# A change to a kernel

A Trainium2 kernel in raw Bass. Each change is traced through the code before it is run; then its result is given, and at the end why.

## The inputs

The reference program's inputs, by name, type and shape:

~~~text
L0_attn_x: float32 [8, 1024, 256]
L0_attn_Wq: float32 [256, 128]
L0_attn_Wk: float32 [256, 128]
L0_attn_Wv: float32 [256, 256]
L0_attn_Wg: float32 [256, 256]
L0_attn_Wgk1: float32 [256, 16]
L0_attn_Wgk2: float32 [16, 128]
L0_attn_bgk2: float32 [128]
L0_attn_Wout: float32 [256, 256]
L0_attn_rms_w: float32 [64]
L0_ffn_ln1_w: float32 [256]
L0_ffn_ln2_w: float32 [256]
L0_ffn_wq: float32 [256, 256]
L0_ffn_wk: float32 [256, 256]
L0_ffn_wv: float32 [256, 256]
L0_ffn_wo: float32 [256, 256]
L0_ffn_gate_w: float32 [8, 256]
L0_ffn_w1: float32 [8, 512, 256]
L0_ffn_w2: float32 [8, 256, 512]
L0_ffn_w3: float32 [8, 512, 256]
~~~

## The kernel

This version passes the check below. Parts that the changes do not touch are left out, as marked.

~~~python
from contextlib import ExitStack
import concourse.bass as bass
from concourse import mybir
def stage_semaphore(nc, stage, name):
    sem = nc.alloc_semaphore(name)
    stage.semaphores.append(sem)
    return sem
class Stage(ExitStack):
    def __init__(self, nc):
        super().__init__()
        self.nc, self.semaphores = nc, []
    def __exit__(self, *error):
# ... lines 13 to 17 left out
def gla_and_projections(nc, ctx, x, Wq, Wk, Wv, Wg, Wgk1, Wgk2, bgk2, Wout, rms_w,
                        ln1_w, wq, wk, wv, x1_d, norm, qk_d, v_d, pair0, n_batches=8):
    P, D, T = 128, 256, 4
    HT = P * T
    C = 32
# ... lines 23 to 25 left out
    f32, f32r = mybir.dt.float32, mybir.dt.float32r
    ALU, ACT, AX = mybir.AluOpType, mybir.ActivationFunctionType, mybir.AxisListType
    def sb(name, shape, dt=f32):
        return ctx.enter_context(nc.sbuf_tensor("a_" + name, shape, dt))
# ... lines 30 to 64 left out
    hi, lo = sb("hi", [P, 4, HT], f32r), sb("lo", [P, 4, HT], f32r)
    front_raw = hi[:].bitcast(f32).rearrange("p j t -> p (j t)")[:, 0:2 * 896].rearrange("p (k n) -> p k n", k=2)
    w_raw = lo[:].bitcast(f32).rearrange("p j t -> p (j t)")[:, 0:6 * D].rearrange("p (j k d) -> p j k d", j=3, k=2)
# ... lines 68 to 71 left out
    names = ("gk_in", "front_in", "w_in", "w_hi", "consts0", "consts", "filled", "zero", "wT_ps", "wT_hi", "wT_done", "gk_ps", "gk1T_done", "raw_done", "front_hi", "front_done",
# ... lines 73 to 77 left out
             "qk2_ps", "hi_done", "lo_done", "v2_ps", "v_done", "st_x1", "st_q", "st_k", "pairs_set", "pair0_in", "pair1_in", "first_ps", "first_red")
# ... lines 79 to 88 left out
    def _(sp):
        two = lambda w: w.rearrange("(k p) n -> p k n", p=P)
        sp.dma_start(xin[:, 0], x_v[0]).then_inc(s["x_in0"], 16)
        for dst, src in ((Wgk1_s[:], two(Wgk1)), (Wgk2_s[:], Wgk2), (bgk_s[:], bgk2.rearrange("(p o) -> p o", o=1))):
            sp.dma_start(dst, src).then_inc(s["gk_in"], 16)
        for dst, src in ((front_raw[:, :, 128:256], two(Wq)), (front_raw[:, :, 256:384], two(Wk)),
                         (front_raw[:, :, 384:640], two(Wv)), (front_raw[:, :, 640:896], two(Wg))):
# ... lines 96 to 98 left out
        for dst, src in ((w_raw[:, 0], two(wq)), (w_raw[:, 1], two(wk)), (w_raw[:, 2], two(wv)), (Wout_s[:], two(Wout)),
# ... lines 100 to 103 left out
        def store_projection(h, which, done):
            if not 0 <= h < N:
                return
            sp.wait_ge(s["lo_done"], 4 * h + 2 * which + 2)
            for part, buf in ((0, hi), (1, lo)):
                sp.dma_start(qk_v[which, part, h // 2, :, :, (h % 2) * HT:(h % 2 + 1) * HT],
                             buf[:, 2 * which:2 * which + 2, :].bitcast(f32)).then_inc(s[done], 16)
# ... lines 111 to 146 left out
    def _(act):
# ... lines 148 to 230 left out
        def rounded(h, j):
# ... lines 232 to 236 left out
            A.copy(hi[:, j], p_g[:, j]).then_inc(s["hi_done"], 1)
# ... lines 238 to 273 left out
    def _(dve):
        V_ = nc.vector
# ... lines 276 to 292 left out
        def normalise(f):
# ... lines 294 to 296 left out
            for t in range(T):
                last = V_.tensor_scalar(xn[:, t], xin[:, f % 3, t], mv[:, t, 0:1], rstd[:, t:t + 1], ALU.subtract, ALU.mult)
# ... lines 299 to 309 left out
        def gated_outputs(h, part):
# ... lines 311 to 314 left out
            V_.tensor_tensor(o_s[:, 2 * part:2 * part + 2].rearrange("p t d -> p (t d)"), p_g[:, part],
                             G[h % 2][:, 2 * part:2 * part + 2].rearrange("p t d -> p (t d)"), ALU.mult).then_inc(s["oG_done"], 1)
        def gate_minimum(f):
# ... lines 318 to 320 left out
            V_.tensor_scalar(zm[:], p_f[:, 2, :], bgk_s[:, 0:1], 0.0, ALU.add, ALU.min).then_inc(s["zm_done"], 1)
        def outputs(h, part):
# ... lines 323 to 327 left out
            V_.tensor_tensor(ov, ov, rs[:, 8 * part:8 * part + 8].rearrange("p (a o) -> p a o", o=1).to_broadcast([P, 2 * H, DV]), ALU.mult).then_inc(s["og_done"], 1)
        def gates(f):
# ... lines 330 to 335 left out
            V_.tensor_scalar(zm[:], zm[:], 1.0 / 16.0, -3.0, ALU.mult, ALU.max).then_inc(s["g1"], 1)
        def running_sums(f):
# ... lines 338 to 340 left out
            V_.tensor_tensor_scan(cum[:], keep[:], zm[:], 0.0, ALU.mult, ALU.add).then_inc(s["cum_done"], 1)
            dve.wait_ge(s["cum_done"], f + 1)
            cc = cum[:].rearrange("p (c j) -> p c j", j=C)
            V_.tensor_tensor(tail[:].rearrange("p (c j) -> p c j", j=C),
                             cc[:, :, C - 1:C].to_broadcast([P, NC, C]), cc, ALU.subtract).then_inc(s["tail_done"], 1)
            V_.tensor_tensor(rel[:].rearrange("p (c j) -> p c j", j=C), cc,
                             cc[:, :, C // 2 - 1:C // 2].to_broadcast([P, NC, C]), ALU.subtract).then_inc(s["rel_done"], 1)
        def layer_sum(h):
# ... lines 349 to 353 left out
            V_.tensor_tensor(x1[:], p_g[:, 0:2].rearrange("p a (e c) -> p (a e) c", e=2), xin[:, h % 3], ALU.add).then_inc(s["x1_done"], 1)
# ... lines 355 to 362 left out
        def decayed(f):
# ... lines 364 to 368 left out
            V_.tensor_tensor(kt[:], k_s[:], e_out[:], ALU.mult)
            V_.tensor_tensor(qt[:], q_s[:], e_in[:], ALU.mult).then_inc(s["qtkt"], 1)
        def attention_input(h):
# ... lines 372 to 374 left out
            for t in range(T):
                V_.tensor_scalar(xr[:, t], x1[:, t], mvb[:, t, 0:1], roots[:, 1, t:t + 1], ALU.subtract, ALU.mult).then_inc(s["xr_done"], 1)
# ... lines 377 to 384 left out
        def attention_input_low(h):
            if not 0 <= h < N:
                return
            for k in range(2):
                dve.wait_ge(s["xrT_done"], 2 * h + (k + 1))
                V_.scalar_tensor_tensor(xrTl[:, k], p_g[:, 2 + k], ln1w_s[:, k:k + 1], xrT[:, k].bitcast(f32), ALU.mult, ALU.subtract).then_inc(s["xrTl_done"], 1)
        def layer_norm(h):
# ... lines 392 to 395 left out
            V_.scalar_tensor_tensor(norm[:, h * T:(h + 1) * T, 1], mvb[:, :, 0], -1.0, roots[:, 0], ALU.mult, ALU.mult)
        def states(f):
# ... lines 398 to 408 left out
            for c in range(NC):
# ... lines 410 to 413 left out
                V_.scalar_tensor_tensor(S[:, c + 1], S[:, c], decay[:, c:c + 1], p_f[:, c % 4, (c // 4) * DV:(c // 4 + 1) * DV],
                                        ALU.mult, ALU.add).then_inc(s["S_step"], 1)
        def rests(h, parts):
            if not 0 <= h < N:
                return
            for j in parts:
                dve.wait_ge(s["hi_done"], 4 * h + j + 1)
                V_.tensor_tensor(lo[:, j], p_g[:, j], hi[:, j].bitcast(f32), ALU.subtract).then_inc(s["lo_done"], 1)
# ... lines 422 to 427 left out
        def weights(j):
            dve.wait_ge(s["wT_ps"], j + 1)
# ... lines 430 to 486 left out
    def _(pool):
# ... lines 488 to 492 left out
        g.affine_select(out=ident[:], in_=ident[:], compare_op=ALU.not_equal, fill=1.0, base=0, pattern=[[-1, P]], channel_multiplier=1)
        m4 = mask.rearrange("p (t c j) -> p t c j", c=4, j=C)
        g.affine_select(out=m4, in_=m4, compare_op=ALU.is_ge, fill=0.0, base=0, pattern=[[0, T], [-C, 4], [0, C]], channel_multiplier=1).then_inc(s["zero"], 1)
        pool.wait_ge(s["zero"], 2)
        g.affine_select(out=m4, in_=m4, compare_op=ALU.is_ge, fill=0.0, base=0, pattern=[[0, T], [C, 4], [1, C]], channel_multiplier=-1).then_inc(s["consts0"], 1)
        def front_root(f):
# ... lines 499 to 501 left out
            g.tensor_scalar(rstd[:], mv[:, :, 1], EPS, None, ALU.add).then_inc(s["rstd_eps"], 1)
            pool.wait_ge(s["rstd_eps"], f + 1)
            g.tensor_tensor(rstd[:], rstd[:], mhalf[:, 0:T], ALU.pow).then_inc(s["rstd_done"], 1)
        def output_roots(h, part):
# ... lines 506 to 509 left out
            g.tensor_scalar(rs[:, at], ss[:, at], EPS, None, ALU.add).then_inc(s["rs_eps"], 1)
            pool.wait_ge(s["rs_eps"], 2 * h + part + 1)
            g.tensor_tensor(rs[:, at], rs[:, at], mhalf[:, at], ALU.pow).then_inc(s["rs_done"], 1)
        def key_tails(f):
# ... lines 514 to 517 left out
            g.tensor_tensor(kh[:], k_s[:], e_tail[:], ALU.mult).then_inc(s["kh_done"], 1)
        def input_roots(h):
# ... lines 520 to 522 left out
            g.tensor_scalar(roots[:, 1], mvb[:, :, 1], 1.0 + EPS, EPS * EPS, ALU.mult, ALU.add).then_inc(s["roots_eps"], 1)
            pool.wait_ge(s["roots_eps"], 2 * h + 1)
            g.tensor_tensor(roots[:, 1], roots[:, 1], mhalf[:, 0:T], ALU.pow).then_inc(s["roots_done"], 1)
            g.tensor_scalar(roots[:, 0], mvb[:, :, 1], EPS, None, ALU.add).then_inc(s["roots_eps"], 1)
            pool.wait_ge(s["roots_eps"], 2 * h + 2)
            g.tensor_tensor(roots[:, 0], roots[:, 0], mhalf[:, 0:T], ALU.pow).then_inc(s["root0_done"], 1)
        def queries(f):
# ... lines 530 to 533 left out
            g.tensor_tensor(qh[:], q_s[:], e_cum[:], ALU.mult).then_inc(s["qh_done"], 1)
# ... lines 535 to 552 left out
    def _(pe):
# ... lines 554 to 563 left out
        def weights(j):
# ... lines 565 to 571 left out
            last.then_inc(s["wT_ps"], 1)
# ... lines 573 to 757 left out
class FirstPairs:
    def __init__(self, nc, ctx):
        f32, f32r = mybir.dt.float32, mybir.dt.float32r
# ... lines 761 to 769 left out
def softmax_attention(nc, ctx, qk_d, v_d, o_d, rd_d, x1_d, wo, gate_w, ln2_w, pair0, ahead, n_batches=8):
    P, N, KT = 128, 1024, 8
    R = 64
    RING = 4
# ... lines 774 to 778 left out
    f32, f32r = mybir.dt.float32, mybir.dt.float32r
    ALU, ACT, AX = mybir.AluOpType, mybir.ActivationFunctionType, mybir.AxisListType
    SCALE = 0.25
    def sb(name, shape, dt=f32):
        return ctx.enter_context(nc.sbuf_tensor("b_" + name, shape, dt))
    def sem(name):
        return stage_semaphore(nc, ctx, "b_" + name)
    qst = [*pair0.qst, *(sb(f"qst{r}", [P, N], f32r) for r in range(2, RING))]
    kst = [*pair0.kst, *(sb(f"kst{r}", [P, N], f32r) for r in range(2, RING))]
    vst = [*pair0.vst, *(sb(f"vst{r}", [P, KT, 2, 32]) for r in range(2, RING))]
# ... lines 789 to 802 left out
    names = ("tiles_set", "zrow_set", "ident0", "id", "m_ps", "m_red", "hi_done", "hl_done", "mT_ps",
             "e_ps", "e_done", "pv_done", "oT_done", "o_stored", "o_free", "ahead_w", "ahead_o", "ahead_id0", "ahead_id", "ahead_n", "ahead_k", "ahead_f", "den_in", "den_rec", "den_hi", "den_done", "den_out",
             *(f"q_in{r}" for r in range(RING)), *(f"m_in{r}" for r in range(RING)), "start")
# ... lines 806 to 821 left out
    def pairs(eng, body):
        for pair in range(PAIRS):
            body(pair, pair // RING, pair % RING, pair < PAIRS - 1, pair < PAIRS - 2, pair < PAIRS - 3)
    block = ctx.enter_context(nc.Block())
    @block.sync
    def _(sp):
        def load(pair, r):
            for h in range(2):
# ... lines 830 to 836 left out
                if pair >= RING:
# ... lines 838 to 862 left out
        def body(pair, i, r, more1, more, more3):
            if more3:
# ... lines 865 to 871 left out
                load(pair + 3, (r + 3) % RING)
            if more1:
                maxima((r + 1) % 2, (r + 1) % RING, pair * SLOTS + (NEG_AT + 4))
# ... lines 875 to 917 left out
    def _(pool):
# ... lines 919 to 921 left out
        g.affine_select(out=ident[:], in_=ident[:], compare_op=ALU.not_equal, fill=1.0, base=0, pattern=[[-1, P]], channel_multiplier=1).then_inc(s["id"], 1)
        def split(pair, half):
# ... lines 924 to 926 left out
            g.tensor_copy(hl[:, :, 0], mxq[half][:]).then_inc(s["hi_done"], 1)
            pool.wait_ge(s["hi_done"], pair + 1)
            g.tensor_tensor(hl[:, :, 1], mxq[half][:], hl[:, :, 0].bitcast(f32), ALU.subtract).then_inc(s["hl_done"], 1)
        split(0, 0)
        g.memset(vst[RING - 1][:], 1.0)
        g.memset(probs[BUFS - 2][:], 1.0)
        g.memset(probs[BUFS - 1][:], 1.0).then_inc(s["start"], 1)
        for r in range(2, RING):
# ... lines 935 to 938 left out
        g.iota(head_i[:], [[1, 16], [0, 16]], base=0, channel_multiplier=-1).then_inc(s["ahead_n"], 1)
        pool.wait_ge(s["ahead_id0"], 1)
        g.affine_select(out=ahead.ident[:], in_=ahead.ident[:], compare_op=ALU.not_equal, fill=1.0, base=0, pattern=[[-1, P]], channel_multiplier=1).then_inc(s["ahead_id"], 1)
# ... lines 942 to 954 left out
    def _(dve):
        V_ = nc.vector
# ... lines 957 to 976 left out
        V_.tensor_scalar(ahead.heads[:].rearrange("p k c -> p (k c)"), head[:], 0.0, None, ALU.is_equal).then_inc(s["ahead_f"], 1)
# ... lines 978 to 985 left out
    def _(pe):
# ... lines 987 to 1003 left out
        def values(step, part):
# ... lines 1005 to 1010 left out
            for h in range(2):
                for a in range(2):
                    last = mm(p_o[32 * (2 * h + a):32 * (2 * h + a) + 32, at:at + 256], vst[step // KT % RING][:, step % KT, h, :],
# ... lines 1014 to 1016 left out
        def max_next(half):
            pair, r = half // 32, half // 32 % RING
            if half % 32 == 0:
                loaded(r, pair // RING)
# ... lines 1021 to 1025 left out
        for part in range(2):
            for g in range(4):
                mm(p_o[32 * g:32 * g + 32, part * 256:part * 256 + 256], vst[RING - 1][:, 0, 0, :], probs[BUFS - 2][:, 0:256], start=(part == 0), stop=False, skip_group_check=True)
# ... lines 1029 to 1060 left out
class ProjectionTiles:
    def __init__(self, nc, ctx, ident):
        P, D, HT = 128, 256, 512
        f32, f32r = mybir.dt.float32, mybir.dt.float32r
        def sb(name, shape, dt=f32):
            return ctx.enter_context(nc.sbuf_tensor("c_" + name, shape, dt))
# ... lines 1067 to 1077 left out
class RowTiles:
    def __init__(self, nc, ctx):
        P, T, D, f32 = 128, 4, 256, mybir.dt.float32
        self.xg0 = ctx.enter_context(nc.sbuf_tensor("xg0", [P, T, D + 2], f32, side="right"))
        self.stored0 = nc.alloc_semaphore("xg_st0")
def output_projection_and_gate(nc, ctx, ahead, rows, o_d, rd_d, x1_d, norm, out_d, xg_d, ones_r, lower_r, slots, counts, w1, w3, w2, raw, n_batches=8):
    P, D, T, NE = 128, 256, 4, 8
    HT = P * T
    EPS = 1e-5
    f32, f32r = mybir.dt.float32, mybir.dt.float32r
    ALU, ACT, AX = mybir.AluOpType, mybir.ActivationFunctionType, mybir.AxisListType
    def sb(name, shape, dt=f32):
        return ctx.enter_context(nc.sbuf_tensor("c_" + name, shape, dt))
# ... lines 1091 to 1097 left out
    base, xg = [sb(f"base{r}", [P, T, D]) for r in range(2)], [rows.xg0, *(sb(f"xg{r}", [P, T, D + 2]) for r in range(1, 3))]
    sq, ms, r_s = sb("sq", [P, D]), sb("ms", [P, T]), sb("r_s", [P, T])
    lg, top, tidx = sb("lg", [P, T, NE]), sb("top", [P, T, 8]), sb("tidx", [P, T, 8], mybir.dt.uint32)
    NT = 2 * n_batches * T
    REGION = NT * P
    C = 2 * T
    i32 = mybir.dt.int32
    whole, lower = sb("whole", [P, P]), sb("lower", [P, P])
    expert_i, expert = sb("expert_i", [P, NE], i32), sb("expert", [P, NE])
    within = sb("within", [P, NE, C + 1])
    chosen = sb("chosen", [P, T, 2])
    hot, cum = [sb(f"hot{r}", [P, NE, C + 1], f32r) for r in range(2)], [sb(f"cum{r}", [P, NE, C + 1], f32r) for r in range(2)]
# ... lines 1110 to 1114 left out
    names = ("lower_done", "iota_done", "start_done", "raw_in", "chosen_done", "hot_done", "cum_done", "slot_ps", "where_done", "slot_done", "wT_ps", "wT_done", "in0", "in1", "sums_in", "sums_rec", "sums_hi", "sums_done", "sums_out", "rd_ps",  "oin0", "oin1", "rd0", "rd1", "in_free", "oT_done", "h_ps", "h_done", "y_done", "ms_done", "ms_eps",
# ... lines 1116 to 1128 left out
    def _(sp):
# ... lines 1130 to 1149 left out
        for j, src in enumerate((w1[0].rearrange("(a p) d -> p a d", p=P), w3[0].rearrange("(a p) d -> p a d", p=P), w2[0].rearrange("(a p) i -> p a i", p=P))):
            sp.dma_start(raw[j].rearrange("p (a d) -> p a d", a=src.shape[1]), src).then_inc(s["raw_in"], 16)
        sp.wait_ge(s["raw_in"], 48)
    @block.gpsimd
    def _(pool):
# ... lines 1155 to 1158 left out
        g.iota(expert_i[:], [[1, NE]], base=0, channel_multiplier=0).then_inc(s["iota_done"], 1)
        pool.wait_ge(s["iota_done"], 1)
        g.memset(within[:, :, 0], 0.0)
        g.affine_select(out=lower[:], in_=lower[:], compare_op=ALU.is_gt, fill=0.0, base=0, pattern=[[1, P]], channel_multiplier=-1).then_inc(s["lower_done"], 1)
        def body(n, half, b, b_next, before, after):
            pool.wait_ge(s["ms_done"], n * T + (T + 1))
            g.tensor_scalar(r_s[:], ms[:], EPS, None, ALU.add).then_inc(s["ms_eps"], 1)
# ... lines 1166 to 1169 left out
    def _(act):
# ... lines 1171 to 1174 left out
        def store_base(n, half):
            act.wait_ge(s["base_done"], n + 1)
            act.dma_start(base_v[n], base[half][:]).then_inc(s[f"st{half}"], 16)
# ... lines 1178 to 1220 left out
    def _(dve):
        V_ = nc.vector
        for n, c in (("in_free", 2), ("ms_done", 1)):
            dve.sem_inc(s[n], c)
        def normalised(n, half, b, before):
# ... lines 1226 to 1230 left out
            V_.tensor_tensor(oT[half][:], oin[half][:], p1[:], ALU.mult).then_inc(s["oT_done"], 1)
        V_.memset(whole[:], 1.0)
        normalised(0, 0, 0, False)
        dve.wait_ge(s["wT_ps"], 1)
# ... lines 1235 to 1258 left out
        def count(n):
# ... lines 1260 to 1265 left out
            V_.tensor_tensor(hot[r][:, :, 1:], chosen[:].rearrange("p t (k o) -> p o (t k)", o=1).to_broadcast([P, NE, C]),
                             expert[:].rearrange("p (e o) -> p e o", o=1).to_broadcast([P, NE, C]), ALU.is_equal).then_inc(s["hot_done"], 1)
            dve.wait_ge(s["hot_done"], 2 * n + 2)
            V_.tensor_tensor_scan(cum[r][:].rearrange("p e c -> p (e c)"), within[:].rearrange("p e c -> p (e c)"), hot[r][:].bitcast(f32).rearrange("p e c -> p (e c)"), 0.0, ALU.mult, ALU.add).then_inc(s["cum_done"], 1)
            dve.wait_ge(s["cum_done"], n + 1)
            if n + 1 < N:
                V_.tensor_copy(hot[1 - r][:, :, 0], cum[r][:, :, C].bitcast(f32)).then_inc(s["hot_done"], 1)
            else:
                V_.tensor_copy(counts[:], cum[r][:, :, C].bitcast(f32)).then_inc(s["hot_done"], 1)
        def place(n):
            r = n % 2
            dve.wait_ge(s["slot_ps"], n + 1)
            V_.tensor_tensor(where[:], p5[:], hot[r][:, :, 1:].bitcast(f32), ALU.mult).then_inc(s["where_done"], 1)
            dve.wait_ge(s["where_done"], n + 1)
            V_.reduce_sum(slots[:, n * C:(n + 1) * C], where[:].rearrange("p e c -> p c e"), AX.X).then_inc(s["slot_done"], 1)
        def shares(n):
            dve.wait_ge(s["ed_done"], n + 1)
            V_.tensor_scalar(den[:], ed[:], 1.0, None, ALU.add).then_inc(s["den_done"], 1)
# ... lines 1284 to 1286 left out
            V_.tensor_tensor(xg[n % 3][:, :, D + 1], ed[:], xg[n % 3][:, :, D], ALU.mult).then_inc(s["share_done"], 1)
# ... lines 1288 to 1292 left out
        V_.tensor_scalar(hot[0][:, :, 0], expert[:], float(REGION // P), None, ALU.mult).then_inc(s["start_done"], 1)
        dve.sem_inc(s["hot_done"], 1)
        def body(n, half, b, b_next, before, after):
# ... lines 1296 to 1302 left out
            for a in range(2):
                V_.tensor_tensor(h[:, 2 * a:2 * a + 2], p2[:, a].rearrange("p (e c) -> p e c", e=2), y[:, 2 * a:2 * a + 2], ALU.add).then_inc(s["h_done"], 1)
# ... lines 1305 to 1307 left out
            V_.tensor_tensor(base[half][:], h[:], x1[half][:], ALU.add).then_inc(s["base_done"], 1)
# ... lines 1309 to 1319 left out
            for t in range(T):
                i = V_.tensor_scalar(xg[n % 3][:, t, 0:D], h[:, t], r_s[:, t:t + 1], None, ALU.mult)
            i.then_inc(s["xg_done"], 1)
        halves(dve, body)
        place(N - 2)
        choose(N - 1)
        count(N - 1)
        place(N - 1)
        shares(N - 1)
    @block.tensor
    def _(pe):
        mm, tr = nc.tensor.matmul, nc.tensor.transpose
        def spread(n, half, b):
            if b > 0:
                pe.wait_ge(s[f"rd{half}"], b * 32)
            if n > 0:
                pe.wait_ge(s["oT_done"], n)
            for k in range(2):
                i = mm(p1[:, k, :], heads[:, k], rd[half][:], start=True, stop=True)
            i.then_inc(s["rd_ps"], 1)
        spread(0, 0, 0)
        for k in range(2):
            for m in range(2):
                tr(p2[:, 0, k * D + m * P:k * D + (m + 1) * P], wo_raw[:, m, k * P:(k + 1) * P], ident[:])
            i = tr(p2[:, 1, k * NE:(k + 1) * NE], gw_raw[:, k * P:(k + 1) * P], ident[0:NE, 0:NE])
        i.then_inc(s["wT_ps"], 1)
        spread(1, 1, 0)
        pe.wait_ge(s["wT_done"], 1)
        def router_transposes(n, half):
            pe.wait_ge(s["xg_done"], n + 1)
            for t in range(T):
                for k in range(2):
                    i = tr(p3[:, k, t * P:(t + 1) * P], xg[n % 3][:, t, k * P:(k + 1) * P], ident[:])
            i.then_inc(s["xgT_ps"], 1)
        def router(n):
            for k in range(2):
                pe.wait_ge(s["xgT_done"], 2 * n + k + 1)
                for t in range(T):
                    i = mm(p4[:, t, :], xgT[:, k, t * P:(t + 1) * P], gwT[:, k, :], start=(k == 0 and t == 0), stop=(k == 1), skip_group_check=True)
            i.then_inc(s["lg_ps"], 1)
        def places(n):
            r = n % 2
            pe.wait_ge(s["cum_done"], n + 1)
            if n > 0:
                pe.wait_ge(s["where_done"], n)
            mm(p5[:], ones_r[:], cum[r][:, :, 0:C], start=True, stop=False)
            mm(p5[:], lower_r[:], hot[r][:, :, 1:], start=False, stop=True).then_inc(s["slot_ps"], 1)
        def body(n, half, b, b_next, before, after):
            n1 = n + 1
            pe.wait_ge(s["oT_done"], n1)
            for t in range(T):
                if before and t % 2 == 0:
                    pe.wait_ge(s["h_done"], 2 * n - 1 + t // 2)
                for k in range(2):
                    i = mm(p2[:, t // 2, (t % 2) * D:(t % 2 + 1) * D], oT[half][:, k, t * P:(t + 1) * P], woT[:, k, :], start=(k == 0), stop=(k == 1))
            i.then_inc(s["h_ps"], 1)
            if before:
                router_transposes(n - 1, 1 - half)
            if n + 2 < N:
                spread(n + 2, half, b + 1)
            if n > 1:
                places(n - 2)
            if before:
                router(n - 1)
        halves(pe, body)
        router_transposes(N - 1, 1)
        places(N - 2)
        router(N - 1)
        places(N - 1)
def invert_places_and_transpose_weights(nc, ctx, rows, ident, ones_r, lower_r, slots, counts, raw, token_of, pick, expert_of, w1, w3, w2, up_hi, up_lo, w2T, NT, TILES):
    P, D, I, NE = 128, 256, 512, 8
    C2 = 2 * NT
    REGION = NT * P
    f32, i32 = mybir.dt.float32, mybir.dt.int32
    ALU, AX = mybir.AluOpType, mybir.AxisListType
    def sb(name, shape, dt=f32):
        return ctx.enter_context(nc.sbuf_tensor("r_" + name, shape, dt))
    ones = sb("ones", [P, P])
    less = sb("less", [P, P], mybir.dt.float32r)
    WIDE = max(P, TILES)
    RING = 16
    lo_tiles, hi_tiles = sb("lo_tiles", [P, RING, P]), sb("hi_tiles", [P, RING, WIDE])
    is_lo, is_hi = [lo_tiles[:, r] for r in range(RING)], [hi_tiles[:, r, 0:TILES] for r in range(RING)]
# ... lines 1403 to 1409 stand in the diff
    is_pad = [sb(f"is_pad{r}", [P, 2, P], mybir.dt.bfloat16) for r in range(2)]
    is_first = [sb(f"is_first{r}", [P, TILES], mybir.dt.bfloat16) for r in range(2)]
    first_i, none_i, pad_i = sb("first_i", [P, TILES], i32), sb("none_i", [P, TILES], i32), sb("pad_i", [P, TILES], i32)
    valid = is_hi[0]
    empty_i, inv_i, choice_i, before_i = (hi_tiles[:, r, 0:TILES].bitcast(i32) for r in range(1, 5))
    val_i, val = spare[1][:, 0:C2], sb("val", [P, C2])
    base_i, base = sb("base_i", [P, NE], i32), sb("base", [P, NE])
    total, full, full_i, tiles, end, begin = sb("total", [P, NE]), sb("full", [P, NE]), sb("full_i", [P, NE], i32), sb("tiles", [P, NE]), sb("end", [P, NE]), sb("begin", [P, NE])
    slot_i, of_i, hi_i, lo_i = (spare[r][:, 0:C2] for r in range(2, 6))
    of, hi, lo = hi_tiles[:, 14, 0:C2], sb("hi", [P, C2]), sb("lo", [P, C2])
    first, first_sum = lo_tiles[:, 8:16].rearrange("p r (c e) -> p (r c) e", e=NE), hi_tiles[:, 15, 0:C2]
    p_s = ctx.enter_context(nc.psum_tensor("r_p_s", [P, 512], f32))
# ... lines 1422 to 1428 stand in the diff
    @block.sync
    def _(sp):
        for e in range(1, NE):
            for j, src in enumerate((w1[e].rearrange("(a p) d -> p a d", p=P), w3[e].rearrange("(a p) d -> p a d", p=P), w2[e].rearrange("(a p) i -> p a i", p=P))):
                sp.wait_ge(s[f"wT_ps{2 * j + 1}"], e)
                sp.dma_start(raw[j].rearrange("p (a d) -> p a d", a=src.shape[1]), src).then_inc(s[f"raw_in{j}"], 16)
        sp.wait_ge(rows.stored0, 16 * len(range(0, NT // 4, 3)))
    @block.scalar
    def _(act):
        for e in range(NE):
            for j in range(6):
                act.wait_ge(s[f"wT_ps{j}"], e + 1)
                if j < 4:
                    nc.scalar.copy(up_hi[:, e, j // 2, j % 2], p_w[j][:]).then_inc(s[f"hi_done{j}"], 1)
                else:
                    nc.scalar.copy(w2T[:, e, 2 * j - 8:2 * j - 6].rearrange("p a n -> p (a n)"), p_w[j][:]).then_inc(s[f"free{j}"], 1)
            for j in range(4):
                act.wait_ge(s[f"rest_ps{j}"], e + 1)
                nc.scalar.copy(up_lo[:, e, j // 2, j % 2], p_w[j][:]).then_inc(s[f"free{j}"], 1)
    @block.gpsimd
    def _(pool):
        g = nc.gpsimd
        g.iota(base_i[:], [[REGION, NE]], base=0, channel_multiplier=0)
        g.iota(iota_i[:], [[1, WIDE]], base=0, channel_multiplier=0)
# ... lines 1453 to 1458 stand in the diff
        done = [0]
        def then(ins):
            done[0] += 1
            ins.then_inc(s["dve"], 1)
            dve.wait_ge(s["dve"], done[0])
        V_.memset(ones[:], 1.0).then_inc(s["ones_done"], 1)
        V_.memset(ones_b[:], 1.0)
        V_.memset(first_i[:, 0:1], 1)
        V_.memset(expert_of[:, 0:1], 0)
        V_.tensor_scalar(less[:], ident[:], -1.0, None, ALU.mult).then_inc(s["less_done"], 1)
        then(V_.tensor_copy(slot_i[:], slots[:]))
# ... lines 1470 to 1476 stand in the diff
        V_.tensor_copy(hi[:], hi_i[:])
        V_.tensor_copy(base[:], base_i[:])
        V_.tensor_copy(iota[:], iota_i[:])
        V_.tensor_copy(early[:], early_i[:])
        then(V_.tensor_copy(val[:], val_i[:]))
        dve.wait_ge(s["n_ps"], 1)
        then(V_.tensor_tensor(total[:], p_n, base[:], ALU.subtract))
        then(V_.tensor_scalar(full[:], total[:], float(P - 1), None, ALU.add))
        then(V_.tensor_copy(full_i[:], full[:]))
        then(V_.tensor_scalar(full_i[:], full_i[:], 7, None, ALU.arith_shift_right))
# ... lines 1487 to 1508 stand in the diff
            dve.wait_ge(s["ex_ps"], 1)
            then(V_.scalar_tensor_tensor(rank[:], p_rank, 1.0, other[:].bitcast(f32), ALU.add, ALU.mult))
            then(V_.tensor_scalar(rank[:], rank[:], -1.0, None, ALU.add))
            then(V_.tensor_scalar(lone[:], tiles[:], 0.0, 4.0 * TILES, ALU.is_equal, ALU.mult))
            then(V_.tensor_tensor(lone[:], lone[:], begin[:], ALU.add))
        def experts_of_tiles():
            then(V_.tensor_copy(ex[:], p_ex))
            V_.tensor_scalar(expert_of[:, 1:TILES + 1], ex[0:1, :], float(NE - 1), None, ALU.min)
            V_.tensor_scalar(none_i[:], ex[:], float(NE), None, ALU.is_ge)
            V_.tensor_tensor(first_i[:, 1:TILES], ex[:, 1:TILES], ex[:, 0:TILES - 1], ALU.not_equal)
        def pads(e):
            r = e % 2
            if e > 1:
                dve.wait_ge(s["pad_ps"], e - 1)
            V_.tensor_scalar(is_first[r][:], iota[:, 0:TILES], lone[:, e:e + 1], None, ALU.is_equal)
            for j in range(2):
                last = V_.tensor_scalar(is_pad[r][:, j], iota[:, 0:P], rank[:, j, e:e + 1], early[:, j:j + 1], ALU.is_equal, ALU.mult)
            last.then_inc(s["pads"], 1)
        per = C2 // NE
        for e in range(NE):
            if e == 1:
                ranks()
                experts_of_tiles()
            if e > 0:
                pads(e - 1)
            if e == NE - 1:
                pads(e)
            for i in range(per):
                column(e * per + i)
        dve.wait_ge(s["pad_ps"], NE)
        V_.tensor_copy(pad_i[:], p_pad)
        dve.wait_ge(s["inv_ps"], C2)
        V_.tensor_scalar(valid[:], p_inv[:], 0.0, None, ALU.is_gt)
        V_.tensor_scalar(empty_i[:], p_inv[:], 0.0, None, ALU.is_equal)
        then(V_.tensor_scalar(inv_i[:], p_inv[:], -1.0, 0.0, ALU.add, ALU.max))
        V_.tensor_scalar(choice_i[:], inv_i[:], 1, None, ALU.bitwise_and)
        then(V_.tensor_scalar(token_of[:], inv_i[:], 1, None, ALU.arith_shift_right))
        then(V_.tensor_copy(before_i[:, 1:TILES], token_of[:, 0:TILES - 1]))
        then(V_.copy_predicated(before_i[:], first_i[:], pad_i[:]))
        then(V_.copy_predicated(before_i[:], none_i[:], lanes_i[:]))
        V_.copy_predicated(token_of[:], empty_i[:], before_i[:])
        then(V_.tensor_tensor(pick[:, :, 1], choice_i[:], valid[:], ALU.mult))
        then(V_.tensor_tensor(pick[:, :, 0], valid[:], pick[:, :, 1], ALU.subtract))
    @block.tensor
    def _(pe):
        mm, tr = nc.tensor.matmul, nc.tensor.transpose
        pe.wait_ge(s["ones_done"], 1)
        mm(p_n, ones[:], counts[:], start=True, stop=True).then_inc(s["n_ps"], 1)
        def column(c):
            pe.wait_ge(s["hot"], c + 1)
            mm(p_inv[:], is_lo[c % RING][:], is_hi[c % RING][:], start=(c == 0), stop=(c == C2 - 1), skip_group_check=True).then_inc(s["inv_ps"], 1)
        def transposes(e, j):
            if e > 0:
                pe.wait_ge(s[f"raw_in{j}"], e * 16)
            for half in range(2):
                b = 2 * j + half
                if e > 0:
                    pe.wait_ge(s[f"free{b}"], e)
                for i in range(4):
                    if j < 2:
                        src = raw[j].rearrange("p (a d) -> p a d", a=4)[:, i, half * P:(half + 1) * P]
                    else:
                        src = raw[j].rearrange("p (a i) -> p a i", a=2)[:, i % 2, (2 * half + i // 2) * P:(2 * half + i // 2 + 1) * P]
                    if j < 2:
                        last = mm(p_w[b][:, i * P:(i + 1) * P], src, ident[:], start=(i == 0), stop=False, is_transpose=True, skip_group_check=True)
                    else:
                        last = tr(p_w[b][:, i * P:(i + 1) * P], src, ident[:])
                last.then_inc(s[f"wT_ps{b}"], 1)
        def rest(e, b):
            pe.wait_ge(s[f"hi_done{b}"], e + 1)
            mm(p_w[b][:], less[:], up_hi[:, e, b // 2, b % 2], start=False, stop=True, skip_group_check=True).then_inc(s[f"rest_ps{b}"], 1)
        def pads(e):
            pe.wait_ge(s["pads"], e + 1)
            for j in range(2):
                last = mm(p_pad, is_pad[e % 2][:, j], is_first[e % 2][:], start=(e == 0 and j == 0), stop=(e == NE - 1 and j == 1), skip_group_check=True)
            last.then_inc(s["pad_ps"], 1)
        per = C2 // NE
        pe.wait_ge(s["less_done"], 1)
        for e in range(NE):
            for j in range(3):
# ... lines 1589 to 1591 left out
            if e == 0:
                pe.wait_ge(s["other_done"], 1)
                mm(p_rank, lower_r[:], other[:], start=True, stop=False, skip_group_check=True)
                mm(p_rank[:, 1], ones_r[:], other[:, 0], start=False, stop=True, skip_group_check=True)
                pe.wait_ge(s["past_done"], 1)
                mm(p_ex, ones_b[:], past[0:NE, :], start=True, stop=True).then_inc(s["ex_ps"], 1)
            if e > 0:
                pads(e - 1)
            if e == NE - 1:
                pads(e)
            for i in range(per):
                column(e * per + i)
def experts(nc, ctx, ident, xg_d, up_hi, up_lo, w2T, raw, ln2_w, token_of, pick, expert_of, out_d, TILES):
    P, D, I, NE = 128, 256, 512, 8
    f32, f32r, i32 = mybir.dt.float32, mybir.dt.float32r, mybir.dt.int32
    ALU, ACT = mybir.AluOpType, mybir.ActivationFunctionType
    def sb(name, shape, dt=f32):
        return ctx.enter_context(nc.sbuf_tensor("d_" + name, shape, dt))
# ... lines 1610 to 1620 left out
    ln2, ids = small[:, 0:2], small[:, 2:8].bitcast(i32)
# ... lines 1622 to 1640 left out
    def _(pool):
# ... lines 1642 to 1649 left out
        def scatter(m, q, i, previous):
# ... lines 1651 to 1658 left out
            g.indirect_dma_start(out_d, bass.IndirectOffsetOnAxis(ap=to[r], axis=0), y[r], None, compute_op=ALU.add).then_inc(s[f"y_out{r}"], 16)
# ... lines 1660 to 1663 left out
        def round(i, first, gathers):
            for q in range(4):
# ... lines 1666 to 1668 left out
                scatter(m, q, i, not first or q > 0)
# ... lines 1670 to 1717 left out
    def _(dve):
        V_ = nc.vector
# ... lines 1720 to 1733 left out
        def scaled(m, r):
            dve.wait_ge(s["xT_ps"], m + 1)
            for k in range(2):
                last = V_.tensor_scalar(xh[r][:, k], p_x[:, k], ln2[:, k:k + 1], None, ALU.mult)
            last.then_inc(s["xh_done"], 1)
            dve.wait_ge(s["xh_done"], m + 1)
            for k in range(2):
                last = V_.scalar_tensor_tensor(xl[r][:, k], p_x[:, k], ln2[:, k:k + 1], xh[r][:, k].bitcast(f32), ALU.mult, ALU.subtract)
            last.then_inc(s["xT_done"], 1)
        def shared(m, q):
            V_.tensor_tensor(part[q], xs[q][:, D:D + 2], pick[:, bass.ds(m, 1), :].rearrange("p o k -> p (o k)"), ALU.mult).then_inc(s["part_done"], 1)
            dve.wait_ge(s["part_done"], m + 1)
            V_.tensor_tensor(share[q], part[q][:, 0:1], part[q][:, 1:2], ALU.add).then_inc(s["share_done"], 1)
        def product(m, r):
# ... lines 1748 to 1750 left out
            V_.tensor_tensor(h, act_s, p_up[r][:, 1], ALU.mult).then_inc(s["h_done"], 1)
# ... lines 1752 to 1754 left out
        def evacuate(m, q):
# ... lines 1756 to 1758 left out
            V_.tensor_scalar(y[q % 2], p_y[:, 0:D], share[q][:, 0:1], None, ALU.mult).then_inc(s["y_done"], 1)
# ... lines 1760 to 1770 left out
        def round(i, first, more):
            for q in range(4):
                m = i * 4 + q
                if not first or q > 1:
                    evacuate(m - 2, (q + 2) % 4)
                product(m, q % 2)
                if not first or q > 0:
# ... lines 1778 to 1789 left out
    def _(pe):
# ... lines 1791 to 1824 left out
        def round(i, first, more):
            if not first:
                e2, e1 = expert(i * 8 - 2), expert(i * 8 - 1)
            for q in range(8):
# ... lines 1829 to 1832 left out
                if first and q == 2:
# ... lines 1834 to 1836 left out
                if not first or q > 1:
                    down(m - 2, r, e2)
                if not first or q > 0:
# ... lines 1840 to 1842 left out
                e2, e1 = (e1 if not first or q > 0 else None), e
# ... lines 1844 to 1852 left out
def layer_kernel(nc, x, Wq, Wk, Wv, Wg, Wgk1, Wgk2, bgk2, Wout, rms_w, ln1_w, ln2_w, wq, wk, wv, wo, gate_w, w1, w2, w3, out):
    B, N, D = x.shape
    P = 128
    NT = B * N // P
    NE = gate_w.shape[0]
    TILES = 2 * NT + NE
    f32, i32 = mybir.dt.float32, mybir.dt.int32
# ... lines 1860 to 1867 left out
    with ExitStack() as ctx:
        def sb(name, shape, dt=f32):
            return ctx.enter_context(nc.sbuf_tensor(name, shape, dt))
        norm = sb("norm", [P, NT, 2])
        counts, ident = sb("counts", [P, NE]), sb("ident", [P, P])
        ones_r, lower_r = sb("ones_r", [P, P], mybir.dt.float32r), sb("lower_r", [P, P], mybir.dt.float32r)
        token_of, pick = sb("token_of", [P, TILES], i32), sb("pick", [P, TILES, 2])
        expert_of = sb("expert_of", [1, TILES + 1], i32)
        first = ExitStack()
        pair0 = FirstPairs(nc, first)
# ... lines 1878 to 1882 left out
        with ExitStack() as tiles:
# ... lines 1884 to 1886 left out
            first.close()
# ... lines 1888 to 1891 left out
        with ExitStack() as weights:
            I = w1.shape[1]
            up_hi, up_lo = (weights.enter_context(nc.sbuf_tensor(n, [P, NE, 2, D // P, I], mybir.dt.float32r)) for n in ("up_hi", "up_lo"))
# ... lines 1895 to 1924 left out
~~~

## The check

Each version is built for the chip and then run in the instruction-level simulator with its race detector on. The run must end, and the outputs must be finite and agree with the reference within bounds. A version can fail by a data race, a semaphore race, a deadlock, NaN or inf, wrong values, a read of memory that it has not written, or a refusal by the build. The simulator fills memory that was never written with NaN and refuses most reads of bytes that still belong to an earlier tile.

## Change 1, to the kernel above

~~~diff
--- before.py
+++ after.py
@@ -1403,7 +1403,8 @@
     spare = [hi_tiles[:, r].bitcast(i32) for r in range(8, 14)]
     iota_i, iota = spare[0], sb("iota", [P, WIDE])
     lanes_i, early_i, early = sb("lanes_i", [P, TILES], i32), sb("early_i", [P, 2], i32), sb("early", [P, 2])
-    which, chose, other, rank = sb("which", [P, 4, NE]), sb("chose", [P, 2, NE]), sb("other", [P, 2, NE], mybir.dt.float32r), sb("rank", [P, 2, NE])
+    chose, other, rank = sb("chose", [P, 2, NE]), sb("other", [P, 2, NE], mybir.dt.float32r), sb("rank", [P, 2, NE])
+    numbers_i, numbers = sb("numbers_i", [P, NE], i32), sb("numbers", [P, NE])
     lone, own, end_of = sb("lone", [P, NE]), sb("own", [P, NE]), sb("end_of", [P, 1])
     past, ex = sb("past", [P, TILES], mybir.dt.bfloat16), sb("ex", [P, TILES])
     ones_b = sb("ones_b", [NE, P], mybir.dt.bfloat16)
@@ -1422,7 +1423,7 @@
     p_n, p_rank, p_ex, p_pad = p_s[:, 0:NE], p_s[:, 16:32].rearrange("p (j e) -> p j e", j=2), p_s[:, 32:32 + TILES], p_s[:, 256:256 + TILES]
     p_inv = ctx.enter_context(nc.psum_tensor("r_p_inv", [P, TILES], f32))
     p_w = [ctx.enter_context(nc.psum_tensor(f"r_p_w{r}", [P, 512], f32)) for r in range(6)]
-    names = ("iotas", "other_done", "past_done", "ex_ps", "pads", "pad_ps", "ones_done", "n_ps", "dve", "hot", "inv_ps", *(f"raw_in{j}" for j in range(3)), *(f"wT_ps{j}" for j in range(6)), *(f"hi_done{j}" for j in range(4)), *(f"rest_ps{j}" for j in range(4)), *(f"free{j}" for j in range(6)), "less_done")
+    names = ("iotas", "other_done", "past_done", "ex_ps", "pads", "pad_ps", "ones_done", "n_ps", "dve", "hot", "inv_ps", *(f"raw_in{j}" for j in range(3)), *(f"wT_ps{j}" for j in range(6)), *(f"hi_done{j}" for j in range(4)), *(f"rest_ps{j}" for j in range(4)), *(f"free{j}" for j in range(6)), "less_done", "of_done", "numbers", "first_done")
     s = {n: stage_semaphore(nc, ctx, "r_" + n) for n in names}
     ctx.semaphores.append(rows.stored0)
     block = ctx.enter_context(nc.Block())
@@ -1453,6 +1454,12 @@
         g.iota(lanes_i[:], [[0, TILES]], base=0, channel_multiplier=1)
         g.iota(early_i[:], [[P, 2]], base=0, channel_multiplier=1)
         g.iota(val_i[:], [[2 * P, NT], [1, 2]], base=1, channel_multiplier=2).then_inc(s["iotas"], 1)
+        g.iota(numbers_i[:], [[1, NE]], base=0, channel_multiplier=0).then_inc(s["numbers"], 1)
+        pool.wait_ge(s["numbers"], 1)
+        g.tensor_copy(numbers[:], numbers_i[:]).then_inc(s["numbers"], 1)
+        pool.wait_ge(s["numbers"], 2)
+        pool.wait_ge(s["of_done"], 1)
+        g.tensor_tensor(first[:], of[:].rearrange("p (c o) -> p c o", o=1).to_broadcast([P, C2, NE]), numbers[:].rearrange("p (o e) -> p o e", o=1).to_broadcast([P, C2, NE]), ALU.is_equal).then_inc(s["first_done"], 1)
     @block.vector
     def _(dve):
         V_ = nc.vector
@@ -1470,7 +1477,7 @@
         V_.tensor_scalar(of_i[:], slot_i[:], REGION.bit_length() - 1, None, ALU.arith_shift_right)
         V_.tensor_scalar(lo_i[:], slot_i[:], P - 1, None, ALU.bitwise_and)
         then(V_.tensor_scalar(hi_i[:], slot_i[:], REGION - 1, None, ALU.bitwise_and))
-        V_.tensor_copy(of[:], of_i[:])
+        V_.tensor_copy(of[:], of_i[:]).then_inc(s["of_done"], 1)
         V_.tensor_copy(lo[:], lo_i[:])
         then(V_.tensor_scalar(hi_i[:], hi_i[:], 7, None, ALU.arith_shift_right))
         dve.wait_ge(s["iotas"], 1)
@@ -1487,22 +1494,24 @@
         then(V_.tensor_copy(tiles[:], full_i[:]))
         then(V_.tensor_tensor_scan(end[:], ones[:, 0:NE], tiles[:], 0.0, ALU.mult, ALU.add))
         then(V_.tensor_tensor(begin[:], end[:], tiles[:], ALU.subtract))
-        then(V_.tensor_tensor(first[:], of[:].rearrange("p (c o) -> p c o", o=1).to_broadcast([P, C2, NE]), iota[:, 0:NE].rearrange("p (o e) -> p o e", o=1).to_broadcast([P, C2, NE]), ALU.is_equal))
+        dve.wait_ge(s["first_done"], 1)
+        two = first[:, 0:4].rearrange("p (t k) e -> p t k e", k=2)
+        then(V_.tensor_tensor(chose[:], two[:, :, 0], two[:, :, 1], ALU.add))
+        V_.tensor_scalar(other[:], chose[:], -1.0, 1.0, ALU.mult, ALU.add).then_inc(s["other_done"], 1)
         then(V_.tensor_tensor(first[:], first[:], begin[:].rearrange("p (o e) -> p o e", o=1).to_broadcast([P, C2, NE]), ALU.mult))
         then(V_.reduce_sum(first_sum[:], first[:], AX.X))
         then(V_.tensor_tensor(hi[:], hi[:], first_sum[:], ALU.add))
-        then(V_.tensor_tensor(which[:], of[:, 0:4].rearrange("p (c o) -> p c o", o=1).to_broadcast([P, 4, NE]), iota[:, 0:NE].rearrange("p (o e) -> p o e", o=1).to_broadcast([P, 4, NE]), ALU.is_equal))
-        two = which[:].rearrange("p (t k) e -> p t k e", k=2)
-        then(V_.tensor_tensor(chose[:], two[:, :, 0], two[:, :, 1], ALU.add))
-        V_.tensor_scalar(other[:], chose[:], -1.0, 1.0, ALU.mult, ALU.add).then_inc(s["other_done"], 1)
         then(V_.tensor_tensor(own[:], end[:], ident[:, 0:NE], ALU.mult))
         then(V_.reduce_sum(end_of[:], own[:], AX.X))
         V_.tensor_scalar(past[:], iota[:, 0:TILES], end_of[:, 0:1], None, ALU.is_ge).then_inc(s["past_done"], 1)
+        GROUP = 8
         def column(c):
             r = c % RING
-            if c >= RING:
-                dve.wait_ge(s["inv_ps"], c - RING + 1)
-            V_.tensor_scalar(is_lo[r][:], iota[:, 0:P], lo[:, c:c + 1], None, ALU.is_equal)
+            if c % GROUP == 0:
+                if c >= RING:
+                    dve.wait_ge(s["inv_ps"], c - RING + GROUP)
+                V_.tensor_tensor(lo_tiles[:, r:r + GROUP], iota[:, 0:P].rearrange("p (o j) -> p o j", o=1).to_broadcast([P, GROUP, P]),
+                                 lo[:, c:c + GROUP].rearrange("p (c o) -> p c o", o=1).to_broadcast([P, GROUP, P]), ALU.is_equal)
             V_.tensor_scalar(is_hi[r][:], iota[:, 0:TILES], hi[:, c:c + 1], val[:, c:c + 1], ALU.is_equal, ALU.mult).then_inc(s["hot"], 1)
         def ranks():
             dve.wait_ge(s["other_done"], 1)
~~~

### Trace

1. The diff, hunk by hunk.
 - Buffers: `which` ([P, 4, NE]) goes; `numbers_i` and `numbers` ([P, NE]) come.
 - `names` gains `of_done`, `numbers`, `first_done`.
 - GpSimd: a sixth iota, a copy to `numbers`, a wait on `of_done`, and an `is_equal` that writes `first`.
 - VectorE: the copy to `of` now increments `of_done`.
 - VectorE: the `is_equal` for `first` and the one for `which` go; a wait on `first_done` comes; `chose` and `other` are computed from `first[:, 0:4]` before `first` is scaled.
 - `column`: one broadcast `tensor_tensor` writes 8 slots of `lo_tiles` at every eighth column, with `inv_ps >= c - RING + GROUP`.

2. Sizes. `P, N, KT = 128, 1024, 8` and `n_batches=8` give NT = 8·1024/128 = 64, so C2 = 128, TILES = 136, WIDE = 136, REGION = 8192, and `per` = 16. `first` is `lo_tiles[:, 8:16]`: 8·128 = 1024 = C2·NE elements, shape [P, 128, 8]. `of` is `hi_tiles` slot 14, `first_sum` is slot 15. The spares are slots 8 to 13. SBUF: 128 bytes per partition leave and 2·32 = 64 arrive, so space does not grow even if each allocation is padded somewhat.

3. Does any line still use `which`? Its definition, its `is_equal` and the `two` view were its printed uses; all three change in the diff. The name `two` now views `first`. The view `first[:, 0:4]` split as "p (t k) e" gives [P, 2, 2, 8]; `two[:, :, 0]` is [P, 2, 8], matching `chose`. The merge of r and c in `first` is contiguous (c steps 8 elements, 16 of them fill one 128-element slot), so the slicing is regular.

4. Who writes `numbers` before it is read? `g.iota(numbers_i[:], [[1, NE]], ...)` takes `numbers` to 1; `pool.wait_ge(s["numbers"], 1)` precedes the copy, whose increment gives 2, and the next wait asks for 2 before the compare. The Trainium skill's GPSIMD page says consecutive Pool instructions are no barrier between cores; here every dependent pair has a wait. Can different increments meet one wait? The second increment is issued only after the wait for 1, so value 1 has one source and value 2 both, in a fixed order.

5. Does GpSimd read a finished `of`? `of_i` is written, then `lo_i`, then `then(... hi_i ...)` waits for that later instruction's completion; after it `V_.tensor_copy(of[:], of_i[:]).then_inc(s["of_done"], 1)`. VectorE is strict FIFO, as the skill states, so `of_i` is complete at that wait. `pool.wait_ge(s["of_done"], 1)` orders the read after the write itself. `of` (slot 14) is untouched by the iotas, which write slots 8 and 9 and private tensors.

6. Is the GpSimd compare legal and of the right value? Operands and output are SBUF fp32, no PSUM: `of` broadcast along e and `numbers` broadcast along c, both [P, 128, 8], matching `first`. `numbers` holds 0 to 7, as `iota[:, 0:NE]` did. `of` is slot >> 13, a small integer exact in fp32. The same engine already runs `tensor_tensor` with `pow` and `mult`; the Trainium skill does not list the compare opcodes for it, and names no limit on them either. Nothing printed contradicts it.

7. Can the two engines deadlock? GpSimd's five iotas have no waits, so `iotas` arrives. VectorE issues the `of` copy before `dve.wait_ge(s["iotas"], 1)`, so `of_done` arrives without GpSimd. VectorE then waits for `n_ps`, which needs only `ones_done`, and later for `first_done`. No cycle.

8. Who else touches `first`'s bytes? Slots 8 to 15 of `lo_tiles` are otherwise written by `column(8)` and later groups, after `first_done` and after `then(V_.reduce_sum(first_sum[:], first[:], AX.X))`. GpSimd's write is complete at `first_done`. Is `chose` read before `first` is scaled in place? Its instruction is wrapped in `then`, so its read ends before the multiply is issued, and the 0/1 values are what `which` held. `begin` is complete through its own `then`.

9. Does the earlier `other_done` expose a bank conflict? TensorE waits for it before writing `p_rank` in bank `p_s`. VectorE's read of `p_n` in that bank finished under `then(V_.tensor_tensor(total[:], p_n, ...))` well before. The VectorE instructions between `other` and `ranks` read only SBUF: `first`, `begin`, `hi`, `first_sum`, `end`, `ident`, `own`, `iota`, `end_of`, `lo`, `val`. `ranks` waits for `ex_ps`, and `ex_ps` follows all those matmuls. `past_done` still guards `past`.

10. `column`, first trips. c = 0: r = 0, no wait, one write to slots 0 to 7 with `lo[:, 0:8]`; then `is_hi[0]`, `hot` 1. c = 1 to 7 write only `is_hi`. c = 8: slots 8 to 15, over the dead `first`. c = 14 and 15 write over `of` and `first_sum`; `first_sum` was consumed by `then(... hi ...)` and `of` by GpSimd before `first_done`. Is the group's write done when TensorE reads `is_lo[c]`? It precedes the `is_hi` instruction on a strict FIFO queue, and that one increments `hot`, which TensorE awaits at c + 1.

11. Middle and last. c = 16: wait `inv_ps >= 8`, so columns 0 to 7, the users of slots 0 to 7 in both rings, are finished; this also covers `is_hi` for c = 16 to 23, which no longer has its own wait. c = 24: wait 16, columns 8 to 15 finished. c = 120: slots 8 to 15, wait 112, columns 104 to 111 finished. Its compare reads up to `lo[:, 127]`; 120 to 128 stays inside C2. Groups never straddle an expert, since 16 is a multiple of 8.

12. Can the coarser wait block? At c = 16 VectorE has raised `hot` to 16 and issued `pads(0)`. TensorE in e = 0 has its rank matmuls served by `other_done` and `past_done`, then columns 0 to 15, so `inv_ps` reaches 16 without later VectorE work. At c = 112 the wait is 104; columns 0 to 111 have `hot`, and TensorE's `pads(6)` and `pads(7)` were already fed. VectorE's `pads(7)` waits `pad_ps >= 6`, met by TensorE's `pads(5)` in e = 6. No cycle.

13. The broadcast compare: `iota[:, 0:P]` as [P, 1, 128] and `lo[:, c:c + 8]` as [P, 8, 1], both widened to [P, 8, 128], output `lo_tiles[:, r:r + 8]` of that shape. Slot k receives j == `lo[:, c + k]`, the former one-hot. All operands start at partition 0, so the two-input quadrant hazard does not arise.

14. Semaphores: three more in a stage of some fifty; the allocation total across stages stands in left-out lines. New waits each have one incrementing engine.

15. Weighing: no fault was found. The riskiest new access is GpSimd's write of `first` over ring slots shared with `column`; `dve.wait_ge(s["first_done"], 1)` closes it, and the ring reuse is closed by `inv_ps >= c - RING + GROUP`. What remains is the builder's view of the GpSimd compare. The forecast is that the version passes.

Verdict before the run: it passes the check (chance of passing: 90 in 100).

### Result

The version was refused by the build.

~~~text
AssertionError: tensor_tensor on nc.gpsimd: is_equal with in0 dt.float32, in1 dt.float32 and out dt.float32 has no Pool-engine datapath: with a floating-point out the Pool engine runs only pow, or add, subtract and mult on floating-point inputs (neuron-cc: NCC_IBIR766 "the Pool engine only supports pow/add/subtract/mult for float TensorTensor", or NCC_IXCG966 / NCC_IXCG083 when in0 is a 32- or 64-bit integer); use nc.vector.tensor_tensor
  line 1930, in kernel: layer_kernel(nc, *args)
  line 1907, in layer_kernel: invert_places_and_transpose_weights(nc, stage, rows, ident, ones_r, lower_r, slots, counts, raw, token_of, pick, expert_of, w1, w3, w2, up_hi, up_lo, w2T, NT, TILES)
  line 1449, in invert_places_and_transpose_weights: @block.gpsimd
  line 1462, in _: g.tensor_tensor(first[:], of[:].rearrange("p (c o) -> p c o", o=1).to_broadcast([P, C2, NE]), numbers[:].rearrange("p (o e) -> p o e", o=1).to_broadcast([P, C2, NE]), ALU.is_equal).then_inc(s["first_done"], 1)
~~~

## Trying a fix

The message refuses `g.tensor_tensor(first[:], of..., numbers..., ALU.is_equal)`, its line 1462: `of`, `numbers` and `first` are all float32, and with a float output the Pool engine runs only pow, add, subtract and mult. The change set this off by moving the compare from VectorE. Step 6 had taken the opcode as legal. No order of events matters; the build stopped first. A repair must give `first` the same 0/1 values with an allowed Pool opcode. Subtract on Pool gives `of` minus `numbers`, exact for small integers, zero only where they match. VectorE then tests for 0.0 after `first_done`, before `chose` reads. Moving the whole compare back would leave Pool no share of it. No other printed Pool `tensor_tensor` uses a compare.

~~~diff
--- before.py
+++ after.py
@@ -1460,5 +1460,5 @@
         pool.wait_ge(s["numbers"], 2)
         pool.wait_ge(s["of_done"], 1)
-        g.tensor_tensor(first[:], of[:].rearrange("p (c o) -> p c o", o=1).to_broadcast([P, C2, NE]), numbers[:].rearrange("p (o e) -> p o e", o=1).to_broadcast([P, C2, NE]), ALU.is_equal).then_inc(s["first_done"], 1)
+        g.tensor_tensor(first[:], of[:].rearrange("p (c o) -> p c o", o=1).to_broadcast([P, C2, NE]), numbers[:].rearrange("p (o e) -> p o e", o=1).to_broadcast([P, C2, NE]), ALU.subtract).then_inc(s["first_done"], 1)
     @block.vector
     def _(dve):
@@ -1496,4 +1496,5 @@
         then(V_.tensor_tensor(begin[:], end[:], tiles[:], ALU.subtract))
         dve.wait_ge(s["first_done"], 1)
+        then(V_.tensor_scalar(first[:], first[:], 0.0, None, ALU.is_equal))
         two = first[:, 0:4].rearrange("p (t k) e -> p t k e", k=2)
         then(V_.tensor_tensor(chose[:], two[:, :, 0], two[:, :, 1], ALU.add))
~~~

Subtract is on the message's list, and VectorE already runs `tensor_scalar` with `is_equal`. The in-place test reads and writes the same elements; `first_done` orders it after Pool's write, and `then` finishes it before `chose` and the multiply. `done[0]` counts the extra step itself, and no buffer or semaphore is added. The remaining risk is a fault the build refusal hid, such as in the eight-slot compare in `column`; its ring waits hold on recounting, so passing is likely. Chance of passing: 90 in 100.

The patched version passed the check.

The run confirms that Pool `subtract` and VectorE's test for 0.0 build and pass, one hunk untested without the other; the patched version was not run on a chip. It cures the fault for the check. "A repair must give `first` the same 0/1 values with an allowed Pool opcode" is too strong: the whole compare on VectorE would also avoid the refused form. Given up is VectorE's relief from a pass over `first`, now with its own `then`.

## Why change 1 failed

The rule comes from the build's message: a Pool `tensor_tensor` with a floating-point output takes only the operations the message lists, and a compare is not among them. The operation and the dtypes decide the case; shapes, waits and ring slots play no part. Before the change these lines were safe because the compare for `first` ran on VectorE.

On a chip. The build refuses this version, so no program exists and nothing reaches a chip.

The trace in hindsight. Step 6 went wrong. It asked whether the compare is legal and closed on "names no limit on them either. Nothing printed contradicts it", which is closing on the absence of a rule. Its evidence was "The same engine already runs `tensor_tensor` with `pow` and `mult`"; that shows two permitted operations and says nothing of a third.

The printed code held a hint. In the kernel before the change, every printed GpSimd `tensor_tensor` uses `pow`, `mult` or `subtract`, while each printed `tensor_tensor` with `is_equal` stands on VectorE, `hot[r]` and the old `first` and `which` among them. Comparisons on GpSimd appear there only as `compare_op` of `affine_select`, a different instruction.

Step 15 did name "the builder's view of the GpSimd compare" as what remained, yet ranked the write of `first` as the riskiest access. Step 14 also miscounts: with the three new names, `names` holds 38 semaphores, and `rows.stored0` makes 39 in the stage, not "some fifty"; this has no bearing on the refusal. Steps 7, 8 and 11, on the order around `first_done` and the ring waits, hold, and the patched version still rests on them.

To carry over. When an elementwise instruction moves from VectorE to GpSimd, check its ALU operation together with its dtypes: by the build's message, a Pool `tensor_tensor` with a floating-point output takes only `pow`, or `add`, `subtract` and `mult` on floating-point inputs, so `is_equal` is refused.
